# A change to a kernel

A Trainium2 kernel in Tile for eight cores. Each change is traced through the code before it is run; then its result is given, and at the end why.

## The inputs

From the reference program:

~~~python
kernel_name = 'mk_sandwich_d1_jaxref_r8_2fe901'
~~~

The reference program's inputs, by name, type and shape, before any split over the cores:

~~~text
L0_attn_x: bfloat16 [1, 2048, 128]
L0_attn_Wq: bfloat16 [128, 128]
L0_attn_Wk: bfloat16 [128, 128]
L0_attn_Wv: bfloat16 [128, 128]
L0_attn_gq: bfloat16 [8]
L0_attn_gk: bfloat16 [8]
L0_attn_Wo: bfloat16 [128, 128]
L0_attn_bo: bfloat16 [128]
L0_attn_ln_w: bfloat16 [128]
L0_attn_ln_b: bfloat16 [128]
L0_ffn_ln_gamma: bfloat16 [128]
L0_ffn_ln_beta: bfloat16 [128]
L0_ffn_router_w: bfloat16 [128, 8]
L0_ffn_gate_up_w: bfloat16 [8, 128, 1024]
L0_ffn_down_w: bfloat16 [8, 512, 128]
L0_ffn_shared_gate_up_w: bfloat16 [128, 256]
L0_ffn_shared_down_w: bfloat16 [128, 128]
~~~

## The kernel

This version passes the check below.

~~~python
import math
import numpy as np
import concourse.bass as bass
import concourse.tile as tile
from concourse import mybir
F32 = mybir.dt.float32
BF16 = mybir.dt.bfloat16
F16 = mybir.dt.float16
ACT = mybir.ActivationFunctionType
ALU = mybir.AluOpType
AX = mybir.AxisListType
NCORES = 8
D = 128
H = 16
HD = 8
TOK = 256
NT = TOK // 128
THRESH = 0.29514
SHARP = 15.0
EPS = 1e-5
E = 8
F = 512
FC = F // 128
SIG10 = 1.0 / (1.0 + math.exp(-10.0))
SIGM10 = 1.0 / (1.0 + math.exp(10.0))
ALL = [list(range(NCORES))]
GROUPS = [(0, 0), (0, 64), (1, 0), (1, 64)]
M = 64
HPM = 128 // M
def input_shard_spec():
    return {"L0_attn_x": (None, ("core_a", "core_b", "hbm"), None)}
def kernel(tc, ins, outs):
    nc = tc.nc
    out = outs[0]
    pid = nc.vector.partition_id()
    NG = len(GROUPS)
    eye = np.eye(128, dtype=np.float16)
    hm = np.zeros((128, H, 32), np.float16)
    for p in range(128):
        hm[p, p // HD, :] = 1.0
    rep = np.zeros((128, 128), np.float16)
    for p in range(128):
        rep[p % HD, p] = 1.0
    iot = np.tile(np.arange(E, dtype=np.float16), (128, 1))
    cen = (np.eye(128) - 1.0 / 128.0).astype(np.float16)
    eye_d = nc.inline_tensor(eye, name="eye_table")
    c16_d = nc.inline_tensor(np.concatenate([rep, hm.reshape(128, -1), iot, cen], axis=1), name="c16_table")
    pos = np.zeros((128, HPM), np.float32)
    for p in range(128):
        pos[p, (p // HD) % HPM] = 1.0
    c32 = np.concatenate([pos, np.full((128, 1), math.sqrt(EPS * D)), np.eye(128)[:, :2], np.ones((128, M))], axis=1).astype(np.float32)
    c32_d = nc.inline_tensor(c32, name="c32_table")
    with (
        tc.sbuf_pool(name="const", bufs=1) as cst,
        tc.sbuf_pool(name="work", bufs=2) as wk,
        tc.sbuf_pool(name="sig", bufs=7) as sgp,
        tc.psum_pool(name="ps_s", bufs=3) as ps_s,
        tc.psum_pool(name="ps_m", bufs=1) as ps_m,
        tc.sbuf_pool(name="gath", bufs=1) as gp,
        tc.manual_schedule(engines={mybir.EngineType.PE, mybir.EngineType.Activation, mybir.EngineType.DVE, mybir.EngineType.Pool}),
    ):
        x_sb = cst.tile([128, NT, D], BF16, name="x_sb")
        nc.sync.dma_start(out=x_sb[:], in_=ins["L0_attn_x"][0].rearrange("(n p) d -> p n d", p=128))
        ident = cst.tile([128, 128], F16, name="ident")
        nc.scalar.dma_start(out=ident[:], in_=eye_d[:])
        wall = cst.tile([128, 3, D], BF16, name="wall")
        nc.sync.dma_start(out=wall[:, 1, :], in_=ins["L0_attn_Wk"][:, :])
        nc.scalar.dma_start(out=wall[:, 0, :], in_=ins["L0_attn_Wq"][:, :])
        lnwb = cst.tile([128, 2], BF16, name="lnwb")
        nc.sync.dma_start(out=lnwb[:, 0:1], in_=ins["L0_attn_ln_w"][:].rearrange("(p o) -> p o", o=1))
        nc.sync.dma_start(out=lnwb[:, 1:2], in_=ins["L0_attn_ln_b"][:].rearrange("(p o) -> p o", o=1))
        consts = cst.tile([128, 256 + H * 32 + E], F16, name="consts")
        nc.sync.dma_start(out=consts[:], in_=c16_d[:])
        nc.sync.dma_start(out=wall[:, 2, :], in_=ins["L0_attn_Wv"][:, :])
        rep_t = consts[0:HD, 0:128]
        hmask = consts[:, 128 : 128 + H * 32].rearrange("p (h q) -> p h q", h=H)
        iota = consts[:, 128 + H * 32 : 128 + H * 32 + E]
        cen_t = consts[:, 128 + H * 32 + E :]
        g8 = cst.tile([HD, 2], BF16, name="g8")
        nc.gpsimd.dma_start(out=g8[:, 0:1], in_=ins["L0_attn_gq"][:].rearrange("(p o) -> p o", o=1))
        nc.gpsimd.dma_start(out=g8[:, 1:2], in_=ins["L0_attn_gk"][:].rearrange("(p o) -> p o", o=1))
        mhalf = cst.tile([128, 1], F32, name="mhalf")
        nc.gpsimd.memset(mhalf[:], -0.5)
        ones = cst.tile([128, 512], F16, name="ones")
        nc.vector.memset(ones[:], 1.0)
        mine = gp.tile([128, 2 * TOK], F16, name="mine")
        every = gp.tile([128, NCORES, 2 * TOK], F16, name="every")
        fin = gp.tile([128, NT, D], BF16, name="fin")
        evs = [gp.tile([M, NCORES, D], BF16, name=f"ev{g}") for g, (n, p0) in enumerate(GROUPS)]
        ccm = tc.collective(replica_groups=ALL, shared_outs=[every[:]] + [e[:] for e in evs], sems=1 + NG)
        cc = ccm.__enter__()
        warm = wk.tile([128, 1], F32, name="warm")
        nc.scalar.activation(out=warm[:], in_=ones[:, 0:1], func=ACT.Sqrt)
        idle_ps = ps_m.tile([128, 512], F32, name="idle_ps", tag="acc")
        def keep_warm(k, ps=None):
            for _ in range(k):
                nc.tensor.matmul(idle_ps[:] if ps is None else ps, lhsT=ones[:, 0:128], rhs=ones[:], start=True, stop=True, skip_group_check=True)
        keep_warm(7)
        st = wk.tile([128, NT, 6], F32, name="st")
        mv = cst.tile([128, NT, 2], F32, name="mv")
        xch = wk.tile([128, NT, D], F16, name="xch")
        for n in range(NT):
            nc.vector.bn_stats(out=st[:, n, :], in_=x_sb[:, n, :])
        for n in range(NT):
            nc.vector.bn_aggr(out=mv[:, n, :], in_=st[:, n, :])
        va = wk.tile([128, 2, NT], F32, name="va")
        nc.vector.tensor_scalar(out=va[:, 1, :], in0=mv[:, :, 1], scalar1=1.0 + EPS, scalar2=EPS * EPS, op0=ALU.mult, op1=ALU.add)
        nc.vector.tensor_scalar(out=va[:, 0, :], in0=mv[:, :, 1], scalar1=EPS, scalar2=None, op0=ALU.add)
        sd = wk.tile([128, 2, NT], F32, name="sd")
        nc.scalar.activation(out=sd[:], in_=va[:], func=ACT.Sqrt)
        rs = cst.tile([128, 2, NT], F32, name="rs")
        nc.vector.reciprocal(out=rs[:], in_=sd[:])
        for n in range(NT):
            nc.vector.tensor_scalar(out=xch[:, n, :], in0=x_sb[:, n, :], scalar1=mv[:, n, 0:1], scalar2=rs[:, 1, n : n + 1], op0=ALU.subtract, op1=ALU.mult)
        rv = wk.tile([128, NT], F32, name="rv")
        nc.vector.tensor_tensor(out=rv[:], in0=rs[:, 0, :], in1=sd[:, 1, :], op=ALU.mult)
        xT_ps = ps_s.tile([128, NT, 128], F16, name="xT_ps", tag="s")
        xT = wk.tile([128, NT, 128], F16, name="xT")
        xTs = wk.tile([128, NT, 128], F16, name="xTs")
        for n in range(NT):
            nc.tensor.transpose(xT_ps[:, n, :], xch[:, n, :], ident[:])
        keep_warm(1)
        for n in range(NT):
            nc.vector.tensor_scalar(out=xTs[:, n, :], in0=xT_ps[:, n, :], scalar1=lnwb[:, 0:1], scalar2=lnwb[:, 1:2], op0=ALU.mult, op1=ALU.add)
        nc.scalar.copy(out=xT[:], in_=xT_ps[:])
        qk_ps = ps_s.tile([128, NT, 512], F32, name="qk_ps", tag="s")
        for n in range(NT):
            nc.tensor.matmul(qk_ps[:, n, 0 : 2 * D], lhsT=xTs[:, n, :], rhs=wall[:, 0:2, :], start=True, stop=True)
        vg_ps = ps_s.tile([128, 2, 512], F32, name="vg_ps", tag="s")
        for n in range(NT):
            nc.tensor.matmul(vg_ps[:, 0, n * D : (n + 1) * D], lhsT=xT[:, n, :], rhs=wall[:, 2, :], start=True, stop=True)
        nc.tensor.matmul(vg_ps[:, 0, NT * D : NT * D + 2], lhsT=rep_t, rhs=g8[:], start=True, stop=True)
        gcol = cst.tile([128, 2], F32, name="gcol")
        keep_warm(4)
        qT = cst.tile([128, TOK], F16, name="qT")
        sq = wk.tile([128, NT, 2 * H, HD], F32, name="sq")
        ss = wk.tile([128, NT, 2 * H], F32, name="ss")
        nrm = wk.tile([128, NT, 2 * H], F32, name="nrm")
        rn = wk.tile([128, NT, 2 * H], F32, name="rn")
        qkh = wk.tile([128, NT, 2 * H, HD], F16, name="qkh")
        dummy = wk.tile([128, 1], F32, name="dummy")
        qmg = [cst.tile([128, H, M], F16, name=f"qm{g}") for g, (n, p0) in enumerate(GROUPS)]
        def make_qm(g, h0, h1):
            n, p0 = GROUPS[g]
            m = M
            a = m // 32
            nc.vector.tensor_tensor(
                out=qmg[g][:, h0:h1, :].rearrange("p h (a q) -> p h a q", q=32),
                in0=qT[:, n * 128 + p0 : n * 128 + p0 + m].rearrange("p (o a q) -> p o a q", o=1, q=32).to_broadcast([128, h1 - h0, a, 32]),
                in1=hmask[:, h0:h1, :].unsqueeze(2).to_broadcast([128, h1 - h0, a, 32]),
                op=ALU.mult,
            )
        v_sb = wk.tile([128, NT, D], F32, name="v_sb")
        bd = cst.tile([128, 2, H, HD], F16, name="bd")
        def l2_scale(n):
            nc.vector.scalar_tensor_tensor(
                out=qkh[:, n],
                in0=rn[:, n, :].unsqueeze(2).to_broadcast([128, 2 * H, HD]),
                scalar=1e12,
                in1=qk_ps[:, n, 0 : 2 * D].rearrange("p (h d) -> p h d", d=HD),
                op0=ALU.min,
                op1=ALU.mult,
            )
        def l2_transpose(n):
            qkT_ps = (ps_s if n else ps_m).tile([128, 2, 128], F16, name="qkT_ps", tag="s" if n else "m")
            for t in (0, 1):
                nc.tensor.transpose(qkT_ps[:, t, :], qkh[:, n, t * H : (t + 1) * H, :].rearrange("p h d -> p (h d)"), ident[:])
            return qkT_ps
        def l2_copy(n, qkT_ps):
            nc.vector.tensor_copy(out=qT[:, n * 128 : (n + 1) * 128], in_=qkT_ps[:, 0, :])
            nc.vector.tensor_copy(out=mine[:, n * 128 : (n + 1) * 128], in_=qkT_ps[:, 1, :])
        for n in range(NT):
            nc.scalar.activation(out=sq[:, n].rearrange("p a b -> p (a b)"), in_=qk_ps[:, n, 0 : 2 * D], func=ACT.Square)
            nc.vector.tensor_reduce(out=ss[:, n, :], in_=sq[:, n], axis=AX.X, op=ALU.add)
        nc.scalar.copy(out=gcol[:], in_=vg_ps[:, 0, NT * D : NT * D + 2])
        for n in range(NT):
            nc.scalar.activation(out=nrm[:, n, :], in_=ss[:, n, :], func=ACT.Sqrt)
        nc.scalar.activation(out=dummy[:], in_=nrm[:, NT - 1, 0:1], func=ACT.Sigmoid)
        for n in range(NT):
            nc.vector.reciprocal(out=rn[:, n, :], in_=nrm[:, n, :])
            l2_scale(n)
        t_ps = [l2_transpose(n) for n in range(NT)]
        keep_warm(2)
        l2_copy(0, t_ps[0])
        make_qm(0, 0, 8)
        make_qm(0, 8, 16)
        l2_copy(1, t_ps[1])
        make_qm(1, 0, 8)
        make_qm(1, 8, 16)
        for n in range(NT):
            nc.scalar.activation(out=v_sb[:, n, :], in_=vg_ps[:, 0, n * D : (n + 1) * D], func=ACT.Copy, scale=rv[:, n : n + 1])
        for t in (1, 0):
            nc.gpsimd.tensor_scalar(out=bd[:, t], in0=hmask[:, :, 0:HD], scalar1=gcol[:, t : t + 1], scalar2=None, op0=ALU.mult)
        flags = {"started": False}
        accs = {}
        kv = [mine] + [None] * (NCORES - 1)
        def unit_list(g, js):
            m = M
            kts = [(j, n) for j in js for n in range(NT)]
            cols = [(j, n, c) for j, n in kts for c in range(0, H * m, 512)]
            return [(g, cols[i : i + 2]) for i in range(0, len(cols), 2)]
        def emit_s(u):
            g, cols = u
            ps = ps_s.tile([128, 2, 512], F32, name="s_ps", tag="s")
            q = qmg[g][:].rearrange("p h q -> p (h q)")
            for k, (j, n, c) in enumerate(cols):
                nc.tensor.matmul(ps[:, k, :], lhsT=kv[j][:, n * 128 : (n + 1) * 128], rhs=q[:, c : c + 512], start=True, stop=True)
            return ps
        def emit_sig(ps):
            sg = sgp.tile([128, 2, 512], F16, name="sg")
            nc.scalar.activation(out=sg[:], in_=ps[:], func=ACT.Sigmoid, bias=-SHARP * THRESH, scale=SHARP)
            return sg
        def emit_av(u, sg):
            g, cols = u
            m = M
            w = HD * (128 // m)
            acc = accs["acc"]
            for k, (j, n, c) in enumerate(cols):
                for b in range(4):
                    i = c // 128 + b
                    nc.tensor.matmul(
                        acc[:, g, i * w : (i + 1) * w],
                        lhsT=sg[:, k, b * 128 : (b + 1) * 128],
                        rhs=kv[j][:, TOK + n * 128 + i * w : TOK + n * 128 + (i + 1) * w],
                        start=not flags["started"],
                        stop=True,
                        skip_group_check=True,
                    )
                    flags["started"] = True
        EARLY = 4
        sched = []
        for g in range(EARLY):
            sched += [(u, False) for u in unit_list(g, [0])]
        NEARLY = len(sched)
        for g in range(NG):
            us = unit_list(g, range(0 if g >= EARLY else 1, NCORES))
            sched += [(u, i == len(us) - 1) for i, u in enumerate(us)]
        pend = []
        def push_s(i):
            u, last = sched[i]
            pend.append((u, emit_sig(emit_s(u)), last))
        push_s(0)
        push_s(1)
        for n in range(NT):
            nc.tensor.matmul(vg_ps[:, 1, n * D : (n + 1) * D], lhsT=mine[:, n * 128 : (n + 1) * 128], rhs=bd[:, 1].rearrange("p h d -> p (h d)"), start=True, stop=True)
        nc.vector.tensor_tensor(out=mine[:, TOK:], in0=vg_ps[:, 1, 0 : NT * D], in1=v_sb[:].rearrange("p n d -> p (n d)"), op=ALU.mult)
        inc = cc.remote_dma_broadcast_einops(every[:], mine[:], remote_sem=cc.sems[0], repeat="R p f -> S p R f")
        cc.wait_inc(cc.sems[0], inc, acquire=[every[:]])
        accs["acc"] = ps_m.tile([128, NG, D], F32, name="acc", tag="acc")
        make_qm(2, 0, H)
        make_qm(3, 0, H)
        for i in range(2, NEARLY):
            push_s(i)
            if len(pend) > 3:
                pu, psg, pl = pend.pop(0)
                emit_av(pu, psg)
        last_copy = None
        for j in range(1, NCORES):
            t = cst.tile([128, 2 * TOK], F16, name=f"kv{j}")
            last_copy = nc.vector.tensor_copy(out=t[:], in_=every[:, bass.ds((pid + j) % NCORES, 1), :].rearrange("p o f -> p (o f)"))
            kv[j] = t
        def later(d):
            tc.add_manual_dep(d.ins, last_copy.ins.name, mybir.DependencyInfo(mybir.DependencyClass.Sync, mybir.DependencyReason.DATA), reason="after the gather")
        def load(shape, src, name, dt=BF16):
            t = cst.tile(shape, dt, name=name)
            later(nc.sync.dma_start(out=t[:], in_=src))
            return t
        wo = load([128, D], ins["L0_attn_Wo"][:, :], "wo")
        c32_t = load([128, HPM + 3 + M], c32_d[:], "c32", F32)
        bob = load([128, D], ins["L0_attn_bo"][:].partition_broadcast(128), "bob")
        gbb = cst.tile([128, 2], BF16, name="gbb")
        later(nc.sync.dma_start(out=gbb[:, 0:1], in_=ins["L0_ffn_ln_gamma"][:].rearrange("(p o) -> p o", o=1)))
        later(nc.sync.dma_start(out=gbb[:, 1:2], in_=ins["L0_ffn_ln_beta"][:].rearrange("(p o) -> p o", o=1)))
        rw = load([128, E], ins["L0_ffn_router_w"][:, :], "rw")
        sgu = load([128, 256], ins["L0_ffn_shared_gate_up_w"][:, :], "sgu")
        sdn = load([128, D], ins["L0_ffn_shared_down_w"][:, :], "sdn")
        guw = cst.tile([128, E, 2 * F], BF16, name="guw")
        dnw = cst.tile([128, E, FC, D], BF16, name="dnw")
        for e in range(E):
            later(nc.sync.dma_start(out=guw[:, e, :], in_=ins["L0_ffn_gate_up_w"][e]))
            later(nc.sync.dma_start(out=dnw[:, e, :, :], in_=ins["L0_ffn_down_w"][e].rearrange("(c p) d -> p c d", p=128)))
        gMg = []
        xc = cst.tile([128, NT, D], F32, name="xc")
        var1 = cst.tile([128, NT], F32, name="var1")
        boc = cst.tile([128, D + 1], F32, name="boc")
        woc = cst.tile([128, D], F16, name="woc")
        bo16 = cst.tile([2, D + 1], F16, name="bo16")
        acc = accs["acc"]
        todo = []
        TO = {
            ("PE", "DVE"): 0.2, ("PE", "ACT"): 0.2, ("ACT", "PE"): 0.18, ("ACT", "DVE"): 0.15, ("DVE", "PE"): 0.16, ("DVE", "ACT"): 0.14,
            ("DVE", "DVE"): 0.12, ("POOL", "DVE"): 0.08, ("ACT", "POOL"): 0.05, ("ACT", "ACT"): 0.05,
        }
        now = {"crit": False}
        class Tile:
            def __init__(self):
                self.readers = []
                self.t = None
        class Op:
            def __init__(self, eng, dur, prio, fn, deps=(), ring=None, bank=None, reads=(), acc=None, reserve=0, after=0.0, kind=None):
                self.eng, self.dur, self.prio, self.fn = eng, dur, prio, fn
                self.deps = list(deps)
                self.ring, self.bank, self.acc, self.reserve, self.after, self.kind = ring, bank, acc, reserve, after, kind
                self.start, self.end, self.crit = None, None, now["crit"]
                for t in reads:
                    t.readers.append(self)
                todo.append(self)
        class Done:
            def __init__(self, eng, end):
                self.eng, self.end, self.start = eng, end, end
        def T(*args, **kw):
            return wk.tile(*args, bufs=1, **kw)
        def f_xc():
            for n in range(NT):
                nc.vector.tensor_scalar(out=xc[:, n, :], in0=x_sb[:, n, :], scalar1=mv[:, n, 0:1], scalar2=None, op0=ALU.subtract)
            nc.vector.tensor_scalar(out=var1[:], in0=mv[:, :, 1], scalar1=1.0 + EPS, scalar2=1.0 + EPS + EPS * EPS, op0=ALU.mult, op1=ALU.add)
        def f_wo():
            wom = wk.tile([128, 2], F32, name="wom")
            nc.vector.tensor_reduce(out=wom[:, 0:1], in_=wo[:], axis=AX.X, op=ALU.add)
            nc.vector.tensor_reduce(out=wom[:, 1:2], in_=bob[:], axis=AX.X, op=ALU.add)
            nc.vector.tensor_scalar(out=wom[:], in0=wom[:], scalar1=1.0 / D, scalar2=None, op0=ALU.mult)
            nc.vector.tensor_scalar(out=woc[:], in0=wo[:], scalar1=wom[:, 0:1], scalar2=None, op0=ALU.subtract)
            nc.vector.tensor_scalar(out=boc[:, 0:D], in0=bob[:], scalar1=wom[:, 1:2], scalar2=None, op0=ALU.subtract)
            nc.vector.tensor_copy(out=boc[:, D:], in_=c32_t[:, HPM : HPM + 1])
        def f_bo():
            nc.vector.tensor_copy(out=bo16[:], in_=boc[0:2])
            bo32 = wk.tile([2, D + 1], F32, name="bo32")
            nc.vector.tensor_tensor(out=bo32[:], in0=boc[0:2], in1=bo16[:], op=ALU.subtract)
            nc.vector.tensor_scalar(out=bo32[:], in0=bo32[:], scalar1=c32_t[0:2, HPM + 2 : HPM + 3], scalar2=None, op0=ALU.mult)
            nc.vector.scalar_tensor_tensor(out=bo16[:], in0=bo16[:], scalar=c32_t[0:2, HPM + 1 : HPM + 2], in1=bo32[:], op0=ALU.mult, op1=ALU.add)
        o_xc = Op("DVE", 0.5, 5, f_xc)
        o_wo = Op("DVE", 1.3, 5, f_wo, after=4.5)
        o_bo = Op("DVE", 1.2, 5, f_bo, [o_wo])
        def gate_ops(g):
            n, p0 = GROUPS[g]
            b, v = Tile(), {}
            def mm():
                v["ps"] = ps_m.tile([128, M], F32, name="gt_ps", tag="m")
                nc.tensor.matmul(v["ps"][:], lhsT=bd[:, 0].rearrange("p h d -> p (h d)"), rhs=qT[:, n * 128 + p0 : n * 128 + p0 + M], start=True, stop=True)
            def mask():
                gM = cst.tile([128, HPM, M], F32, name=f"gM{g}")
                for hh in range(HPM):
                    nc.vector.tensor_scalar(out=gM[:, hh, :], in0=v["ps"][:], scalar1=c32_t[:, hh : hh + 1], scalar2=None, op0=ALU.mult)
                gMs[g] = gM
            gMs = gM_of
            o = Op("PE", 0.05, 4, mm, [o_bo], bank=b)
            return Op("DVE", 0.4, 5, mask, [o], reads=[b])
        gM_of = {}
        o_gM = [gate_ops(g) for g in range(NG)]
        o_s, o_sig, o_av, last_av = [], [], [], {}
        st = {}
        def unit_ops(i):
            u, last = sched[i]
            r = Tile()
            def fs():
                st["s", i] = emit_s(u)
            def fsig():
                st["g", i] = emit_sig(st.pop(("s", i)))
            o_s.append(Op("PE", 0.53, 1.5, fs, o_s[-1:], ring=r, kind="S"))
            deps = [o_s[-1]] + o_sig[-1:]
            if len(o_sig) + len(pend) >= 7:
                deps.append(o_av[len(o_sig) + len(pend) - 7])
            o_sig.append(Op("ACT", 0.904, 3, fsig, deps, reads=[r], kind="sig"))
            o_av.append(Op("PE", 0.2, 5, lambda: emit_av(u, st.pop(("g", i))), [o_sig[-1], o_av[-1]], acc="w", reserve=int(last), kind="av"))
            if last:
                last_av[u[0]] = o_av[-1]
        for k, (u, sg, last) in enumerate(pend):
            o_av.append(Op("PE", 0.2, 5, lambda u=u, sg=sg: emit_av(u, sg), [Done("ACT", 0.3 + 0.904 * k)] + o_av[-1:], acc="w", kind="av"))
        for i in range(NEARLY, len(sched)):
            unit_ops(i)
        be = 128 // M
        batches = [[E]] + [list(range(i, i + be)) for i in range(0, E, be)]
        NB = len(batches)
        ws = [len(es) * (FC if es[0] < E else 1) * M for es in batches]
        def rest(g):
            tail = now["crit"] = g == NG - 1
            n, p0 = GROUPS[g]
            m = M
            P = slice(p0, p0 + m)
            pc = -0.5 - 0.05 * g
            pm = 3.0 + 0.3 * g if g >= NG - 1 else 0.55
            v = {}
            def f_cg():
                v["cg"] = T([128, D], F16, name="cg", tag=f"cg{g}")
                nc.vector.tensor_copy(out=v["cg"][:], in_=acc[:, g, :])
                nc.vector.memset(acc[:, g, 0:m], 0.0)
            def f_cT():
                v["cT_ps"] = ps_m.tile([128, 128], F16, name="cT_ps", tag="m")
                nc.tensor.transpose(v["cT_ps"][:], v["cg"][:], ident[:])
            def f_gm():
                v["cT"] = T([128, HPM, m], F16, name="cT", tag=f"cT{g}")
                nc.vector.tensor_tensor(out=v["cT"][:], in0=v["cT_ps"][:].rearrange("p (a b) -> p a b", a=HPM), in1=gM_of[g][:], op=ALU.mult)
            def f_amm():
                v["s"] = T([128, 2], F32, name="s12", tag=f"s12{g}")
                v["junk"] = T([128, 2, D + 1], F32, name="junk", tag=f"junk{g}")
                a_ps = v["a"] = v["a_ps"] = ps_m.tile([128, D + 1], F32, name="a_ps", tag="m")
                if tail:
                    nc.tensor.matmul(a_ps[P, :], lhsT=ones[0:2, 0:m], rhs=bo16[:], start=True, stop=False)
                for hh in range(HPM):
                    nc.tensor.matmul(a_ps[P, 0:D], lhsT=v["cT"][:, hh, :], rhs=woc[:], start=hh == 0 and not tail, stop=hh == HPM - 1)
            def f_a():
                a = v["a"] = T([128, D + 1], F32, name="a", tag=f"a{g}")
                nc.gpsimd.memset(a[P, D:], math.sqrt(EPS * D))
                nc.vector.tensor_tensor(out=a[P, 0:D], in0=v["a_ps"][P, 0:D], in1=boc[P, 0:D], op=ALU.add)
            def f_s1():
                a, s = v["a"], v["s"]
                if tail:
                    nc.scalar.activation(out=v["junk"][P, 0], in_=a[P], func=ACT.Square, scale=1.0 / math.sqrt(D), accum_out=s[P, 0:1])
                else:
                    nc.vector.scalar_tensor_tensor(out=v["junk"][P, 0], in0=a[P], scalar=1.0 / D, in1=a[P], op0=ALU.mult, op1=ALU.mult, accum_out=s[P, 0:1])
            def f_s2():
                nc.vector.scalar_tensor_tensor(
                    out=v["junk"][P, 1, 0:D], in0=v["a"][P, 0:D], scalar=2.0 * (1.0 + EPS) / D, in1=xc[P, n, :], op0=ALU.mult, op1=ALU.mult, accum_out=v["s"][P, 1:2]
                )
            def f_r1():
                v["r1"] = T([128, 1], F32, name="r1", tag=f"r1{g}")
                nc.gpsimd.tensor_tensor(out=v["r1"][P], in0=v["s"][P, 0:1], in1=mhalf[P], op=ALU.pow)
            def f_v2():
                r1 = v["r1"]
                v2 = v["v2"] = T([128, 2], F32, name="v2", tag=f"v2{g}")
                nc.vector.scalar_tensor_tensor(out=v2[P, 0:1], in0=r1[P], scalar=-EPS * (1.0 + EPS), in1=v["s"][P, 1:2], op0=ALU.mult, op1=ALU.add)
                nc.vector.scalar_tensor_tensor(out=v2[P, 1:2], in0=v2[P, 0:1], scalar=r1[P], in1=var1[P, n : n + 1], op0=ALU.mult, op1=ALU.add)
            def f_r2():
                v["r2"] = T([128, 1], F32, name="r2", tag=f"r2{g}")
                nc.gpsimd.tensor_tensor(out=v["r2"][P], in0=v["v2"][P, 1:2], in1=mhalf[P], op=ALU.pow)
            def f_x1c():
                v["x1c"] = T([128, D], F32, name="x1c", tag=f"x1c{g}")
                nc.vector.scalar_tensor_tensor(out=v["x1c"][P], in0=v["a"][P, 0:D], scalar=v["r1"][P], in1=xc[P, n, :], op0=ALU.mult, op1=ALU.add)
            def f_xb():
                v["xb"] = T([128, D], F16, name="xb", tag=f"xb{g}")
                nc.vector.tensor_scalar(out=v["xb"][P], in0=v["x1c"][P], scalar1=v["r2"][P], scalar2=None, op0=ALU.mult)
            def f_bTmm():
                v["bT_ps"] = ps_m.tile([128, 128], F16, name="bT_ps", tag="m")
                nc.tensor.transpose(v["bT_ps"][:, :m], v["xb"][P], ident[P, p0 : p0 + m])
            def f_bT():
                v["bT"] = T([128, 128], F16, name="bT", tag=f"bT{g}")
                nc.vector.tensor_scalar(out=v["bT"][:, :m], in0=v["bT_ps"][:, :m], scalar1=gbb[:, 0:1], scalar2=gbb[:, 1:2], op0=ALU.mult, op1=ALU.add)
            def f_l():
                l_ps = ps_m.tile([128, 256], F32, name="l_ps", tag="m")
                v["l_ps"] = l_ps[:, 0:E]
                nc.tensor.matmul(v["l_ps"][P], lhsT=v["bT"][:, :m], rhs=rw[:], start=True, stop=True)
                gu = v["shared"] = l_ps[:, 128:256].rearrange("p (a q) -> p a q", a=2)
                gus[0] = (gu[:, 0, :], gu[:, 1, :])
                for i in range(2):
                    nc.tensor.matmul(gu[:, i, :], lhsT=sgu[:, i * 128 : (i + 1) * 128], rhs=v["bT"][:, :m], start=True, stop=True)
            def f_mx():
                v["mx"] = T([128, 8], F32, name="mx", tag=f"mx{g}")
                nc.vector.max(out=v["mx"][P], in_=v["l_ps"][P])
            def f_ix():
                ix = T([128, 8], mybir.dt.uint32, name="ix", tag=f"ix{g}")
                nc.vector.max_index(out=ix[P], in_max=v["mx"][P], in_values=v["l_ps"][P])
                e12 = v["e12"] = T([128, 3, E], F32, name="e12", tag=f"e12{g}")
                nc.vector.tensor_tensor(
                    out=e12[P, 0:2], in0=iota[P].unsqueeze(1).to_broadcast([m, 2, E]), in1=ix[P, 0:2].unsqueeze(2).to_broadcast([m, 2, E]), op=ALU.is_equal
                )
                nc.vector.tensor_tensor(out=e12[P, 2], in0=e12[P, 0], in1=e12[P, 1], op=ALU.subtract)
            def f_w2():
                mx = v["mx"]
                w2 = v["w2"] = T([128, 1], F32, name="w2", tag=f"w2{g}")
                nc.scalar.activation(out=w2[P], in_=mx[P, 1:2], func=ACT.Sigmoid, bias=mx[P, 0:1], scale=-1.0)
            def f_cm():
                v["comb"] = T([128, E], F16, name="comb", tag=f"comb{g}")
                e12 = v["e12"]
                nc.vector.scalar_tensor_tensor(out=v["comb"][P], in0=e12[P, 2], scalar=v["w2"][P], in1=e12[P, 1], op0=ALU.mult, op1=ALU.add)
            def f_cb():
                cb = v["cb"] = ps_m.tile([128, 512], F32, name="cb", tag="m")
                for e in range(E):
                    nc.tensor.matmul(
                        cb[:, e * m : (e + 1) * m], lhsT=v["comb"][P, e : e + 1].to_broadcast([m, 128]), rhs=ident[P, p0 : p0 + m], start=True, stop=True
                    )
            e0 = E // 2 if tail else 0
            def f_cbs():
                v["cbs"] = T([128, e0, m], F16, name="cbs")
                nc.scalar.copy(out=v["cbs"][:].rearrange("p e q -> p (e q)"), in_=v["cb"][:, : e0 * m])
            def f_combT():
                v["combT"] = T([128, E, m], F16, name="bTc", tag=f"bTc{g}")
                nc.vector.tensor_tensor(
                    out=v["combT"][:, e0:],
                    in0=v["cb"][:, e0 * m : E * m].rearrange("p (e q) -> p e q", q=m),
                    in1=v["bT"][:, :m].rearrange("p (o q) -> p o q", o=1).to_broadcast([128, E - e0, m]),
                    op=ALU.mult,
                )
            gus, gks, gcs, ps, sgs, hs = {}, {}, {}, {}, {}, {}
            bk = [Tile() for _ in range(6)]
            cg = Op("DVE", 0.28, 0, f_cg, [last_av[g]], acc="r", reserve=-1)
            cT = Op("PE", 0.07, 1, f_cT, [cg], bank=bk[0])
            gm = Op("DVE", 0.2, pc, f_gm, [cT, o_gM[g]], reads=[bk[0]])
            amm = Op("PE", 0.25 if tail else 0.13, 1, f_amm, [gm], bank=bk[1])
            a = amm if tail else Op("DVE", 0.2, pc, f_a, [amm], reads=[bk[1]])
            s1 = Op("ACT" if tail else "DVE", 0.25 if tail else 0.2, pc, f_s1, [a, amm], reads=[bk[1]] if tail else [])
            s2 = Op("DVE", 0.2, pc, f_s2, [a, amm] + ([s1] if tail else []), reads=[bk[1]] if tail else [])
            r1 = Op("POOL", 0.5, 0, f_r1, [s1])
            v2 = Op("DVE", 0.33, pc, f_v2, [r1, s2])
            x1c = Op("DVE", 0.27, pc + 0.05, f_x1c, [r1, v2], reads=[bk[1]] if tail else [])
            r2 = Op("POOL", 0.5, 0, f_r2, [v2])
            xb = Op("DVE", 0.2, pc, f_xb, [r2, x1c])
            bTm = Op("PE", 0.05, 1, f_bTmm, [xb], bank=bk[2])
            bT = Op("DVE", 0.22, pc, f_bT, [bTm], reads=[bk[2]])
            lm = Op("PE", 0.14, 1, f_l, [bT], bank=bk[3])
            mx = Op("DVE", 0.08, pc, f_mx, [lm], reads=[bk[3]])
            ix = Op("DVE", 0.45, pc, f_ix, [mx], reads=[bk[3]])
            w2 = Op("ACT", 0.19, 0, f_w2, [mx])
            cm = Op("DVE", 0.08, pc, f_cm, [ix, w2])
            cb = Op("PE", 0.27, 1, f_cb, [cm], bank=bk[4])
            combT = Op("DVE", 0.33 if tail else 0.6, pc, f_combT, [cb], reads=[bk[4]])
            if tail:
                cbs = Op("ACT", 0.27, 0, f_cbs, [cb], reads=[bk[4]])
            def gu_mm(k, half):
                for i, e in enumerate(batches[k]):
                    for f in range(FC):
                        o = (i * FC + f) * m
                        w0 = half * F + f * 128
                        rhs = v["combT"][:, e, :m] if half and e >= e0 else v["bT"][:, :m]
                        nc.tensor.matmul(gus[k][half][:, o : o + m], lhsT=guw[:, e, w0 : w0 + 128], rhs=rhs, start=True, stop=True)
            def gate_and_up(k):
                t = ps_s.tile([128, 2, 512], F32, name="gu_ps", tag="s")
                gus[k] = (t[:, 0, :], t[:, 1, :])
                gu_mm(k, 0)
                gu_mm(k, 1)
            def pair_mm(k, half):
                t = ps_s.tile([128, 2, 512], F32, name="gu_ps", tag="s")
                for i in range(2):
                    gus.setdefault(k + i, [None, None])[half] = t[:, i, :]
                    gu_mm(k + i, half)
            def shared_copy():
                gk = T([128, 2, m], F16, name="gsh", tag=f"gsh{g}")
                nc.scalar.copy(out=gk[:], in_=v["shared"])
                gks[0, 0], gks[0, 1] = gk[:, 0, :], gk[:, 1, :]
            def act_copy(k, half):
                gks[k, half] = T([128, ws[k]], BF16 if half else F16, name="gk", tag=f"gk{g}{k}{half}")
                nc.scalar.copy(out=gks[k, half][:, : ws[k]], in_=gus[k][half][:, : ws[k]])
            parts = [[k] for k in range(NB)] if tail else [list(range(0, 1 + NB // 2)), list(range(1 + NB // 2, NB))]
            part_of, off, wp = {}, {}, []
            for i, part in enumerate(parts):
                o = 0
                for k in part:
                    part_of[k], off[k] = i, o
                    o += ws[k]
                wp.append(o)
            def cut(ts, k):
                return ts[part_of[k]][:, off[k] : off[k] + ws[k]]
            def clip_part(k):
                i, w = part_of[k], ws[k]
                if i not in gcs:
                    gcs[i] = T([128, wp[i]], F16, name="gc", tag=f"gc{g}{i}")
                    ps[i] = T([128, wp[i]], BF16, name="p", tag=f"p{g}{i}")
                src = gks[k, 0][:, :w] if (k, 0) in gks else gus[k][0][:, :w]
                nc.vector.tensor_scalar(out=cut(gcs, k), in0=src, scalar1=-10.0, scalar2=10.0, op0=ALU.max, op1=ALU.min)
            def sigma(i):
                sgs[i] = T([128, wp[i]], F16, name="sgm", tag=f"sgm{g}{i}")
                nc.scalar.activation(out=sgs[i][:], in_=gcs[i][:], func=ACT.Sigmoid)
            def p_part(k):
                w = ws[k]
                nc.vector.tensor_tensor(out=cut(ps, k), in0=cut(gcs, k), in1=gks[k, 1][:, :w] if (k, 1) in gks else gus[k][1][:, :w], op=ALU.mult)
            def weigh(i):
                (k,) = parts[i]
                a = batches[k][0]
                sv = sgs[i][:].rearrange("p (e f q) -> p e f q", f=FC, q=m)
                nc.vector.tensor_tensor(out=sv, in0=sv, in1=v["cbs"][:, a : a + be].unsqueeze(2).to_broadcast([128, be, FC, m]), op=ALU.mult)
            def h_part(i):
                hs[i] = T([128, wp[i]], BF16, name="h", tag=f"h{g}{i}")
                nc.vector.tensor_tensor(out=hs[i][:], in0=ps[i][:], in1=sgs[i][:], op=ALU.mult)
            yT_ps = acc[:, g, 0:m]
            def y_mm(k):
                es = batches[k]
                nf = FC if es[0] < E else 1
                for i, e in enumerate(es):
                    for f in range(nf):
                        o = (i * nf + f) * m
                        nc.tensor.matmul(
                            yT_ps, lhsT=dnw[:, e, f, :] if e < E else sdn[:], rhs=cut(hs, k)[:, o : o + m], start=False, stop=True, skip_group_check=True
                        )
            ys, prev, gcd, pd = [], [], {}, {}
            gts, upd = {0: (lm, bk[3])}, {0: (lm, bk[3])}
            if tail:
                for k, half in ((1, 0), (1, 1), (3, 0), (3, 1)):
                    r = Tile()
                    late = half and batches[k][0] >= e0
                    prev = [Op("PE", 0.54, 2, lambda k=k, half=half: pair_mm(k, half), prev + [combT if late else bT], ring=r, kind="gu")]
                    (upd if half else gts).update({k: (prev[0], r), k + 1: (prev[0], r)})
            for k in range(NB):
                c0, c1 = (g, k, 0) in BY_ACT, (g, k, 1) in BY_ACT
                big = k > 0
                if big and not tail:
                    r = Tile()
                    prev = [Op("PE", 0.53, 1.4, lambda k=k: gate_and_up(k), [combT] + prev, ring=r, kind="gu")]
                    gts[k] = upd[k] = (prev[0], r)
                (src, r0), (up, r1) = gts[k], upd[k]
                if tail and not big:
                    c0 = c1 = True
                    up = src = Op("ACT", 0.17, 0.5, shared_copy, [src, ix], reads=[r0])
                else:
                    if c0:
                        src = Op("ACT", 0.48, 2, lambda k=k: act_copy(k, 0), [src], reads=[r0])
                    if c1:
                        up = Op("ACT", 0.48, 2, lambda k=k: act_copy(k, 1), [up], reads=[r1])
                gcd[k] = Op("DVE", (0.2 if c0 else 0.6) if big else 0.14, pm if big or tail else pc, lambda k=k: clip_part(k), [src] if big else [src, ix], reads=[] if c0 else [r0])
                pd[k] = Op("DVE", (0.34 if c1 else 0.6) if big else 0.14, pm + 0.1 if big or tail else pc, lambda k=k: p_part(k), [gcd[k], up], reads=[] if c1 else [r1])
                part = parts[part_of[k]]
                if all(kk in pd for kk in part):
                    i = part_of[k]
                    n1 = wp[i] / 512
                    sg = Op("ACT", 0.09 + 0.43 * n1, 1, lambda i=i: sigma(i), [gcd[kk] for kk in part])
                    if tail and big and batches[k][0] < e0:
                        sg = Op("DVE", 0.34, pm - 0.05, lambda i=i: weigh(i), [sg, cbs])
                    h = Op("DVE", 0.07 + 0.27 * n1, pm - 0.1, lambda i=i: h_part(i), [pd[kk] for kk in part] + [sg])
                    for kk in part:
                        ys.append(Op("PE", 0.27 if kk else 0.04, 4, lambda kk=kk: y_mm(kk), [h, cg] + ys[-1:], acc="w", reserve=int(len(ys) == NB - 1)))
            def f_yT():
                v["yT"] = T([128, 128], F16, name="yT", tag=f"yT{g}")
                nc.vector.tensor_copy(out=v["yT"][:, :m], in_=yT_ps)
            slot = g == NG - 2
            def f_fmm():
                if slot:
                    nc.vector.memset(acc[:, 0, :], 0.0)
                    v["f_ps"] = acc[:, 0, :]
                    return
                f_ps = v["f_ps"] = ps_m.tile([128, D + 1], F32, name="f_ps", tag="m")
                if tail:
                    nc.tensor.matmul(f_ps[P, D:], lhsT=c32_t[0:1, HPM + 3 :], rhs=c32_t[0:1, HPM : HPM + 1], start=True, stop=True, skip_group_check=True)
            def f_fmm2():
                nc.tensor.matmul(v["f_ps"][P, 0:D], lhsT=v["yT"][:, :m], rhs=cen_t, start=not slot, stop=True, skip_group_check=True)
            def f_f():
                f = v["f"] = T([128, D + 1], F32, name="f", tag=f"f{g}")
                nc.gpsimd.memset(f[P, D:], math.sqrt(EPS * D))
                nc.vector.tensor_copy(out=f[P, 0:D], in_=v["f_ps"][P, 0:D])
            def f_s3():
                s3 = v["s3"] = T([128, 1], F32, name="s3", tag=f"s3{g}")
                junk2 = T([128, D + 1], F32, name="junk2", tag=f"junk2{g}")
                if tail:
                    f = v["f"] = v["f_ps"]
                    nc.scalar.activation(out=junk2[P], in_=f[P], func=ACT.Square, scale=1.0 / math.sqrt(D), accum_out=s3[P])
                else:
                    f = v["f"]
                    nc.vector.scalar_tensor_tensor(out=junk2[P], in0=f[P], scalar=1.0 / D, in1=f[P], op0=ALU.mult, op1=ALU.mult, accum_out=s3[P])
            def f_r3():
                v["r3"] = T([128, 1], F32, name="r3", tag=f"r3{g}")
                nc.gpsimd.tensor_tensor(out=v["r3"][P], in0=v["s3"][P], in1=mhalf[P], op=ALU.pow)
            def f_xr():
                v["xr"] = T([128, D], F32, name="xr", tag=f"xr{g}")
                nc.gpsimd.tensor_scalar(out=v["xr"][P], in0=v["x1c"][P], scalar1=mv[P, n, 0:1], scalar2=None, op0=ALU.add)
            def f_fin():
                if not tail:
                    fr = T([128, D], F32, name="fr", tag="fr")
                    nc.gpsimd.tensor_scalar(out=fr[P], in0=v["f"][P, 0:D], scalar1=v["r3"][P], scalar2=None, op0=ALU.mult)
                    nc.gpsimd.tensor_tensor(out=fin[P, n, :], in0=fr[P], in1=v["xr"][P], op=ALU.add)
                    return
                nc.vector.scalar_tensor_tensor(out=fin[P, n, :], in0=v["f"][P, 0:D], scalar=v["r3"][P], in1=v["xr"][P], op0=ALU.mult, op1=ALU.add)
            def f_out():
                ev = evs[g]
                k = cc.remote_dma_broadcast_einops(ev[:], fin[P, n, :], remote_sem=cc.sems[1 + g], repeat="R p f -> S p R f")
                cc.wait_inc(cc.sems[1 + g], k, acquire=[ev[:]])
                nc.sync.dma_start(out=out[0].rearrange("(r t) d -> t r d", r=NCORES)[n * 128 + p0 : n * 128 + p0 + m], in_=ev[:])
            yT = Op("DVE", 0.13, 0.5, f_yT, [ys[-1]], acc="r", reserve=0 if slot else -1)
            if slot:
                fm = Op("DVE", 0.15, 4, f_fmm, [yT_of[0], cg], acc="r")
                fm2 = Op("PE", 0.12, 0, f_fmm2, [yT, fm], acc="w")
                f = Op("DVE", 0.2, 0.5, f_f, [fm2], acc="r", reserve=-1)
            else:
                fm = Op("PE", 0.05, 1, f_fmm, [ys[-1]], bank=bk[5])
                fm2 = Op("PE", 0.12, 1, f_fmm2, [yT, fm])
            yT_of[g] = yT
            if tail:
                s3 = Op("ACT", 0.25, 0, f_s3, [fm2], reads=[bk[5]])
            else:
                if not slot:
                    f = Op("DVE", 0.2, 3, f_f, [fm2], reads=[bk[5]])
                s3 = Op("DVE", 0.2, 3, f_s3, [f])
            r3 = Op("POOL", 0.5, 1, f_r3, [s3])
            xr = Op("POOL", 0.4, 4.5, f_xr, [x1c])
            o_fin = Op("DVE" if tail else "POOL", 0.27 if tail else 1.0, 3, f_fin, [r3, xr], reads=[bk[5]] if tail else [])
            Op("POOL", 1.0, 2, f_out, [o_fin])
        BY_ACT = {(2, 3, 0), (2, 4, 0), (3, 1, 0), (3, 2, 0), (3, 3, 0), (3, 4, 0), (3, 2, 1)}
        yT_of = {}
        for g in range(NG - 1):
            rest(g)
        warm_ps = []
        warm_on = Op("PE", 0.01, 2.5, lambda: warm_ps.append(ps_s.tile([128, 2, 512], F32, name="warm_ps", tag="s")), o_s[-1:], ring=Tile(), kind="warm")
        rest(NG - 1)
        free = {"PE": 0.0, "ACT": 2.1, "DVE": 0.2, "POOL": 0.0}
        rings = []
        for k in range(3):
            t = Tile()
            t.readers.append(Done("ACT", 0.3 + 0.904 * k))
            rings.append(t)
        banks = [Tile()]
        state = {"gu": Tile(), "pe": 0.0, "dve": 0.0, "res": 0, "since": 9, "nsig": len(o_sig)}
        def ready(o):
            t = o.after
            for d in o.deps:
                if d.end is None:
                    return None
                t = max(t, d.end + TO.get((d.eng, o.eng), 0.0))
            if state["nsig"] > 0 and o.kind not in ("S", "sig", "av"):
                t += {"ACT": 0.5, "PE": 0.25}.get(o.eng, 0.0)
            for tile, pool, back in ((o.ring, rings, 3), (o.bank, banks, 1)):
                if tile is not None:
                    for d in pool[-back].readers:
                        if d.end is None:
                            return None
                        t = max(t, d.end + 0.1)
            if o.acc == "w":
                if state["res"] and o.prio:
                    return None
                t = max(t, state["dve"] + 0.17)
            elif o.acc == "r":
                t = max(t, state["pe"] + 0.2)
            if o.kind == "gu" and state["nsig"] > 0:
                if state["since"] < 2:
                    return None
                for d in state["gu"].readers:
                    if d.end is None:
                        return None
                    t = max(t, d.end - 0.7)
            return t
        def rank(o):
            return o.prio + (0 if o.crit or state["nsig"] else 1)
        def wait(o, other):
            d = rank(o) - rank(other)
            return (0.6 if d > 0 and other.crit and not o.crit and not state["nsig"] else 0.4 if d > 0.9 else 0.1) * o.dur
        order = []
        while todo:
            best = {}
            for o in todo:
                t = ready(o)
                if t is None:
                    continue
                t = max(t, free[o.eng])
                best.setdefault(o.eng, []).append((t, o))
            pick = None
            for eng, c in best.items():
                t0, o0 = min(c, key=lambda x: (x[0], rank(x[1])))
                t1, o1 = min([x for x in c if x[0] <= t0 + wait(o0, x[1])], key=lambda x: (rank(x[1]), x[0]))
                if pick is None or t1 < pick[0]:
                    pick = (t1, o1)
            t, o = pick
            o.start, o.end = t, t + o.dur
            free[o.eng] = o.end
            todo.remove(o)
            order.append(o)
            if o.ring is not None:
                rings.append(o.ring)
                state["since"] = 0 if o.kind == "gu" else state["since"] + 1
                if o.kind == "gu":
                    state["gu"] = o.ring
            if o.bank is not None:
                banks.append(o.bank)
            if o.kind == "sig":
                state["nsig"] -= 1
            if o.acc == "w":
                state["pe"] = max(state["pe"], o.end)
            elif o.acc == "r":
                state["dve"] = max(state["dve"], o.end)
            state["res"] += o.reserve
        pe, ring_left = 0.0, 3
        for o in sorted(order, key=lambda o: o.start):
            if o.eng == "PE":
                if warm_ps and ring_left > 0 and o.ring is None:
                    for _ in range(int(0.5 * (o.start - pe) / 0.055)):
                        nc.tensor.matmul(warm_ps[0][:, 0, 0:128], lhsT=ones[:, 0:128], rhs=ones[:, 0:128], start=True, stop=True, skip_group_check=True)
                pe = o.end
            if warm_ps and o.ring is not None:
                ring_left -= 1
            o.fn()
        ccm.__exit__(None, None, None)
~~~

## The check

Each version is built for the chip and then run in the instruction-level simulator with its race detector on. The run must end, and the outputs must be finite and agree with the reference within bounds. A version can fail by a data race, a semaphore race, a deadlock, NaN or inf, wrong values, a read of memory that it has not written, or a refusal by the build. The simulator fills memory that was never written with NaN and refuses most reads of bytes that still belong to an earlier tile. Tile gives a tile its slot at its first write; tiles of one tag take their slots in the order in which the code first writes them, while other ready work may be reordered; a deadlock over slots is found when the kernel is built.

## Change 1, to the kernel above

~~~diff
--- before.py
+++ after.py
@@ -27,6 +27,22 @@
 GROUPS = [(0, 0), (0, 64), (1, 0), (1, 64)]
 M = 64
 HPM = 128 // M
+ORDER = [
+    11, 14, 15, 17, 12, 20, 23, 18, 13, 1, 2, 26, 21, 16, 19, 24, 22, 29, 27, 32, 25, 35, 3, 30, 33, 4, 38, 36, 41, 5, 28, 31, 44, 6, 7, 34, 39, 8, 42,
+    47, 37, 50, 40, 9, 45, 48, 51, 43, 46, 53, 56, 49, 10, 54, 59, 52, 55, 62, 182, 57, 60, 183, 58, 65, 184, 185, 61, 186, 68, 63, 66, 187, 71, 64, 69,
+    67, 0, 72, 189, 74, 188, 77, 70, 190, 80, 75, 191, 192, 193, 78, 194, 73, 195, 83, 196, 81, 86, 76, 84, 197, 199, 87, 79, 198, 82, 203, 89, 204,
+    200, 92, 201, 90, 93, 95, 85, 88, 202, 205, 206, 96, 91, 98, 207, 94, 101, 99, 97, 235, 102, 104, 107, 100, 208, 105, 103, 209, 210, 110, 106, 236,
+    108, 237, 216, 109, 111, 217, 218, 113, 238, 112, 239, 116, 240, 211, 212, 241, 119, 114, 242, 243, 117, 115, 122, 244, 245, 213, 219, 214, 120,
+    123, 118, 125, 121, 220, 246, 247, 128, 124, 221, 222, 248, 215, 249, 131, 223, 126, 224, 129, 250, 251, 134, 252, 256, 127, 132, 130, 257, 253,
+    254, 137, 225, 140, 255, 226, 135, 258, 259, 138, 133, 141, 143, 227, 260, 228, 229, 144, 136, 146, 147, 139, 149, 150, 261, 152, 153, 230, 288,
+    142, 289, 269, 262, 145, 263, 232, 148, 290, 264, 231, 155, 156, 291, 158, 270, 335, 271, 292, 159, 161, 272, 293, 151, 154, 265, 294, 233, 273,
+    157, 266, 295, 162, 164, 275, 160, 267, 296, 165, 167, 274, 297, 298, 299, 268, 276, 300, 301, 170, 168, 277, 302, 285, 303, 171, 173, 305, 278,
+    176, 234, 304, 309, 279, 310, 163, 280, 281, 179, 306, 282, 166, 174, 307, 177, 169, 172, 283, 308, 175, 284, 286, 180, 178, 181, 311, 344, 345,
+    346, 314, 347, 312, 315, 348, 349, 313, 350, 322, 317, 323, 351, 353, 326, 316, 352, 324, 327, 354, 355, 287, 325, 356, 357, 328, 330, 318, 365,
+    375, 358, 319, 329, 366, 360, 359, 331, 383, 369, 376, 382, 367, 320, 321, 390, 332, 361, 333, 377, 370, 407, 362, 384, 391, 378, 340, 364, 396,
+    334, 371, 336, 363, 385, 379, 337, 397, 338, 386, 380, 368, 372, 373, 393, 374, 398, 343, 381, 387, 399, 392, 388, 394, 339, 400, -17, 389, 395,
+    401, 341, 403, 402, -4, 404, 405, 406, 408, 409, 342,
+]
 def input_shard_spec():
     return {"L0_attn_x": (None, ("core_a", "core_b", "hbm"), None)}
 def kernel(tc, ins, outs):
@@ -488,9 +504,9 @@
             amm = Op("PE", 0.25 if tail else 0.13, 1, f_amm, [gm], bank=bk[1])
             a = amm if tail else Op("DVE", 0.2, pc, f_a, [amm], reads=[bk[1]])
             s1 = Op("ACT" if tail else "DVE", 0.25 if tail else 0.2, pc, f_s1, [a, amm], reads=[bk[1]] if tail else [])
-            s2 = Op("DVE", 0.2, pc, f_s2, [a, amm] + ([s1] if tail else []), reads=[bk[1]] if tail else [])
+            s2 = Op("DVE", 0.2, pc, f_s2, [a, amm, o_xc] + ([s1] if tail else []), reads=[bk[1]] if tail else [])
             r1 = Op("POOL", 0.5, 0, f_r1, [s1])
-            v2 = Op("DVE", 0.33, pc, f_v2, [r1, s2])
+            v2 = Op("DVE", 0.33, pc, f_v2, [r1, s2, o_xc])
             x1c = Op("DVE", 0.27, pc + 0.05, f_x1c, [r1, v2], reads=[bk[1]] if tail else [])
             r2 = Op("POOL", 0.5, 0, f_r2, [v2])
             xb = Op("DVE", 0.2, pc, f_xb, [r2, x1c])
@@ -677,89 +693,11 @@
         warm_ps = []
         warm_on = Op("PE", 0.01, 2.5, lambda: warm_ps.append(ps_s.tile([128, 2, 512], F32, name="warm_ps", tag="s")), o_s[-1:], ring=Tile(), kind="warm")
         rest(NG - 1)
-        free = {"PE": 0.0, "ACT": 2.1, "DVE": 0.2, "POOL": 0.0}
-        rings = []
-        for k in range(3):
-            t = Tile()
-            t.readers.append(Done("ACT", 0.3 + 0.904 * k))
-            rings.append(t)
-        banks = [Tile()]
-        state = {"gu": Tile(), "pe": 0.0, "dve": 0.0, "res": 0, "since": 9, "nsig": len(o_sig)}
-        def ready(o):
-            t = o.after
-            for d in o.deps:
-                if d.end is None:
-                    return None
-                t = max(t, d.end + TO.get((d.eng, o.eng), 0.0))
-            if state["nsig"] > 0 and o.kind not in ("S", "sig", "av"):
-                t += {"ACT": 0.5, "PE": 0.25}.get(o.eng, 0.0)
-            for tile, pool, back in ((o.ring, rings, 3), (o.bank, banks, 1)):
-                if tile is not None:
-                    for d in pool[-back].readers:
-                        if d.end is None:
-                            return None
-                        t = max(t, d.end + 0.1)
-            if o.acc == "w":
-                if state["res"] and o.prio:
-                    return None
-                t = max(t, state["dve"] + 0.17)
-            elif o.acc == "r":
-                t = max(t, state["pe"] + 0.2)
-            if o.kind == "gu" and state["nsig"] > 0:
-                if state["since"] < 2:
-                    return None
-                for d in state["gu"].readers:
-                    if d.end is None:
-                        return None
-                    t = max(t, d.end - 0.7)
-            return t
-        def rank(o):
-            return o.prio + (0 if o.crit or state["nsig"] else 1)
-        def wait(o, other):
-            d = rank(o) - rank(other)
-            return (0.6 if d > 0 and other.crit and not o.crit and not state["nsig"] else 0.4 if d > 0.9 else 0.1) * o.dur
-        order = []
-        while todo:
-            best = {}
-            for o in todo:
-                t = ready(o)
-                if t is None:
-                    continue
-                t = max(t, free[o.eng])
-                best.setdefault(o.eng, []).append((t, o))
-            pick = None
-            for eng, c in best.items():
-                t0, o0 = min(c, key=lambda x: (x[0], rank(x[1])))
-                t1, o1 = min([x for x in c if x[0] <= t0 + wait(o0, x[1])], key=lambda x: (rank(x[1]), x[0]))
-                if pick is None or t1 < pick[0]:
-                    pick = (t1, o1)
-            t, o = pick
-            o.start, o.end = t, t + o.dur
-            free[o.eng] = o.end
-            todo.remove(o)
-            order.append(o)
-            if o.ring is not None:
-                rings.append(o.ring)
-                state["since"] = 0 if o.kind == "gu" else state["since"] + 1
-                if o.kind == "gu":
-                    state["gu"] = o.ring
-            if o.bank is not None:
-                banks.append(o.bank)
-            if o.kind == "sig":
-                state["nsig"] -= 1
-            if o.acc == "w":
-                state["pe"] = max(state["pe"], o.end)
-            elif o.acc == "r":
-                state["dve"] = max(state["dve"], o.end)
-            state["res"] += o.reserve
-        pe, ring_left = 0.0, 3
-        for o in sorted(order, key=lambda o: o.start):
-            if o.eng == "PE":
-                if warm_ps and ring_left > 0 and o.ring is None:
-                    for _ in range(int(0.5 * (o.start - pe) / 0.055)):
-                        nc.tensor.matmul(warm_ps[0][:, 0, 0:128], lhsT=ones[:, 0:128], rhs=ones[:, 0:128], start=True, stop=True, skip_group_check=True)
-                pe = o.end
-            if warm_ps and o.ring is not None:
-                ring_left -= 1
-            o.fn()
+        assert sorted(k for k in ORDER if k >= 0) == list(range(len(todo)))
+        for k in ORDER:
+            if k >= 0:
+                todo[k].fn()
+            else:
+                for _ in range(-k):
+                    nc.tensor.matmul(warm_ps[0][:, 0, 0:128], lhsT=ones[:, 0:128], rhs=ones[:, 0:128], start=True, stop=True, skip_group_check=True)
         ccm.__exit__(None, None, None)
~~~

### Trace

1. The diff, hunk by hunk.
- Hunk 1 adds a literal list `ORDER`. It touches no memory itself.
- Hunk 2 adds `o_xc` to the dependency lists of `s2` and `v2`. These read `xc` and `var1`.
- Hunk 3 removes the time-model scheduler and its loop. An assert and a walk over `todo[k].fn()` replace it, with negative entries issuing warm matmuls. This decides the emission order for PSUM tag "m" (1 slot), ring "s" (3 slots), the `sg` ring (7 slots) and the `acc` bank.

2. Numbering of `todo`, which is no longer consumed.
- `o_xc`, `o_wo`, `o_bo` are 0, 1, 2. The gate pairs are 3 to 10.
- Eight early units are pushed and popped down to three, so the pending AVs are 11 to 13.
- Each g gives 7·2·2 = 28 columns, or 14 units; 56 units take 14 to 181, with S_i = 14+3i, sig_i = 15+3i, av_i = 16+3i.
- `rest(0)` has 53 ops, 182 to 234. `rest(1)` is 235 to 287.
- `rest(2)` has two extra ACT copies, 288 to 342. `warm_on` is 343.
- The tail is 344 to 409 (365 to 368 are the pair matmuls).

The total is 410. The list's largest entry is 409, and the walks below meet the indices once each, so the assert agrees.

3. Is `xc` written before its first read? The list has `67, 0, 72, 189, 74, 188`, so 0 precedes s2 (188) and v2 (190). The later groups come after. The added dependencies have no reader left, since `ready` is gone; they change nothing.

4. Ring "s": does any tile take a slot before the reader of the tile three back is emitted?
- First trips: S3 (23) needs sig0 (15), emitted. S4 (26) needs sig1 (18), emitted.
- First mix: S25, S26, S27, then 205. 205 needs sig25 (90), emitted. S28 (98) needs 93 and S29 (101) needs 96. S30 (104) needs 206 and 207, both before it.
- Middle: the sequence is S45, 261, S46, 269, S47, S48, S49, 272. S47 (155) needs 262 and 263; S49 (161) needs 270 and 271; 272 needs sig47 (156). S52 (170) needs 273 and 274. All stand earlier.
- End: 311, 314, 322 need 174, 177, 180. 326 needs 312 and 313. 365 needs 315 and 316. 366 needs 323 and 325. 367 needs 327 and 329. 368 needs 375 and 382. The warm tile, first written at -17, needs 377 and 383. All are emitted earlier.

So the emission order is itself an order in which every slot becomes free.

5. Tag "m" with a single slot. The first writes run 3, 5, 7, 9, 183, 185, 194, 196, 201, 236, 238, 247, 249, 254, 228, 289, 291, 300, 302, 281, 307, 345, 347, 355, 357, 362, 403.
- 227 only calls `tile()`; its first write is 228, and no other "m" write comes between them.
- lm0 (196) is read by 197, 198, 203, 204, all before 201.
- lm1 (249) is read by 250, 251, 256, 257, then 254 is emitted.
- 228 is read by 229, before 289.
- 302 is read by 303, 304, 309, 310, before 281. 281 is read by 282, before 307; 307 by 308, before 345.
- In the tail 347 is read by 348, 349 and 352, all before 355. 357 is read by 358, 359, 369, before 362. 362 is read by 364 and 363, before 403.

No cycle over the slot appears.

6. The `sg` ring: sig_i reuses the slot of av_{i-7} (sig4 that of pending AV 11). Sig7 (36) comes after av0 (16); sig46 (153) after av39 (133); sig52 (171) after av45 (151); sig55 (180) after av48 (160). It closes.

7. The accumulator bank. `acc` is 4·128·4 = 2048 bytes, one bank.
- cg0 (182) follows av13 (55); cg1 (235) follows av27 (97); cg2 (288) follows av41 (139); cg3 (344) follows av55 (181).
- Each cg zeroes `acc[:, g, 0:m]` before its y matmuls, which use `start=False`. The Trainium skill's page on PSUM states that VectorE writes leave the written bits alone, and that a zero seed is right whether the bit is set or clear.
- Could the memset 335 of `acc[:, 0, :]` erase a live value? yT0 (226) has copied it, after the last y matmul of group 0 (225). 336 comes later and nothing else writes that slice.
- No later matmul in this bank has `start=True`, so no bits are cleared under a running sum. Engine clashes within the bank are ordered by the dependency tracking, which treats overlap by bank.

8. Are Python values and tiles produced before use?
- Group 0: h0 (212) follows 204, 207, 210, 211; 223 follows 218, 221, 222. y order is 213, 214, 215, 224, 225, then 226.
- Group 1: 264 follows 256, 259, 262; 276 follows 271, 274, 275; 277, 278, 279, 281 in turn.
- Group 2: 317 follows 309, 312, 315; 318 follows 316; 330 follows 324 and 328; 331 follows 325 and 329. y is 319, 320, 321, 332, 333, then 334.
- Tail: 366 covers experts 0 to 3, below `e0` = 4, so it reads `bT` (356), ready. 368 covers 4 to 7 and reads `combT` (363), ready. 379 follows 364 and 378; 387 follows 386. 394 follows 392 and 393; 400 follows 398 and 399. y is 374, 381, 389, 395, 401.
- Gate masks 4, 6, 8, 10 precede 184, 237, 290, 346.

9. Warm matmuls: is `warm_ps[0]` present at -17? 343 stands before it. The target is the warm tile alone, with `ones` as operands. No later ring tile waits for that slot, and the -4 writes the same tile on the same engine.

10. The broadcasts: 234 follows 233; 287 follows 286; 409 follows 408; 342 follows 341. Now group 3's goes out before group 2's. Each has its own `cc.sems[1 + g]` and `evs[g]`, and all eight cores run the same list, so a Pool wait in `f_out` cannot meet a core in another order. `fin` slices are disjoint by P and n.

11. Removed waits: the scheduler held only modelled times. No semaphore line went with it; real ordering comes from the tile accesses, and DMA loads are still tied by `later`. `o_wo`'s `after=4.5` was a time estimate; `f_wo` still depends on the loads it reads.

12. Weighing. The riskiest places are the single "m" slot around 227/228 and 280/281 and the ring at 365 to 368. Both close because every reader of the displaced tile is listed earlier (229 before 289, 310 before 281, 382 before 368). `ORDER` is a permutation that respects each dependency traced. The forecast is a pass, with the residue in parts of the collective's code that the lines do not print.

Verdict before the run: it passes the check (chance of passing: 92 in 100).

### Result

The version passed the check.

## Why change 1 passed

A near version read memory that it had not written, or went out of bounds:

~~~text
concourse.bass_interp.WorkerFailure: Worker process crashed during simulation: 1 (exit code 1), 2 (exit code 1), 3 (exit code 1), 4 (exit code 1), 5 (exit code 1), 6 (exit code 1), 7 (exit code 1), 8 (exit code 1)
Worker 1 raised RuntimeError: Attempt to read data for sbuf tensor xc_375 (id: 69) accessed memory that's uninitialized
(The other workers' errors are in this exception's `raised`, and on stderr.)
~~~

From that version to this one:

~~~diff
--- before.py
+++ after.py
@@ -29,18 +29,18 @@
 HPM = 128 // M
 ORDER = [
-    14, 17, 15, 20, 11, 12, 23, 18, 1, 13, 21, 26, 24, 29, 16, 27, 19, 32, 22, 25, 30, 35, 33, 28, 2, 3, 31, 38, 36, 41, 34, 4, 44, 39, 42, 5, 37, 47,
-    40, 6, 45, 7, 48, 43, 50, 51, 8, 53, 46, 54, 56, 9, 49, 10, 57, 52, 59, 55, 62, 182, 60, 183, 65, 184, 58, 185, 68, 63, 61, 66, 71, 64, 69, 186,
-    188, 67, 74, 72, 77, 70, 73, 80, 75, 187, 189, 190, 191, 78, 192, 193, 81, 194, 83, 76, 84, 195, 79, 196, 86, 197, 89, 198, 199, 82, 203, 200, 87,
-    90, 204, 92, 201, 93, 95, 85, 88, 96, 202, 0, 205, 91, 98, 94, 99, 206, 101, 207, 102, 97, 104, 105, 235, 107, 236, 108, 208, 237, 238, 209, 110,
-    100, 111, 211, 216, 239, 103, 210, 113, 106, 114, 116, 109, 112, 240, 217, 241, 218, 242, 243, 244, 119, 219, 115, 245, 212, 117, 246, 122, 213,
-    220, 120, 222, 118, 247, 248, 121, 125, 123, 249, 221, 250, 252, 214, 128, 215, 251, 256, 131, 253, 257, 254, 126, 129, 134, 132, 223, 124, 255,
-    224, 258, 259, 135, 225, 260, 137, 138, 127, 130, 140, 143, 261, 227, 226, 133, 262, 141, 263, 146, 136, 228, 139, 144, 269, 147, 288, 229, 149,
-    289, 270, 290, 142, 271, 264, 150, 152, 291, 145, 155, 153, 292, 293, 294, 158, 295, 265, 156, 296, 272, 159, 148, 297, 266, 273, 298, 285, 299,
-    267, 161, 151, 274, 275, 154, 162, 300, 301, 268, 164, 302, 167, 230, 232, 157, 276, 303, 304, 165, 309, 310, 277, 278, 170, 305, 168, 279, 280,
-    281, 306, 335, 173, 171, 174, 282, 160, 307, 283, 231, 233, 308, 176, 179, 311, 163, 312, 177, 166, 180, 284, 169, 172, 313, 175, 178, 181, 344,
-    314, 286, 345, 322, 346, 315, 316, 347, 348, 350, 323, 349, 351, 326, 353, 327, 324, 317, 352, 328, 354, 329, 355, 330, 356, 365, 375, 357, 325,
-    318, 366, 331, 319, 358, 376, 382, 320, 321, 359, 367, 360, 234, 340, 377, 332, 361, 378, 343, 333, 369, 383, 287, -3, 362, 370, 396, 390, 384, 371,
-    334, 372, 385, 364, 386, 363, -3, 336, 337, 397, 373, 391, 379, 338, 393, 380, 368, 398, 339, 387, 392, 388, 394, 399, 374, 400, -10, 381, -17, 389,
-    395, 401, 341, 403, 407, 342, 402, -4, 404, 405, 406, 408, 409,
+    11, 14, 15, 17, 12, 20, 23, 18, 13, 1, 2, 26, 21, 16, 19, 24, 22, 29, 27, 32, 25, 35, 3, 30, 33, 4, 38, 36, 41, 5, 28, 31, 44, 6, 7, 34, 39, 8, 42,
+    47, 37, 50, 40, 9, 45, 48, 51, 43, 46, 53, 56, 49, 10, 54, 59, 52, 55, 62, 182, 57, 60, 183, 58, 65, 184, 185, 61, 186, 68, 63, 66, 187, 71, 64, 69,
+    67, 0, 72, 189, 74, 188, 77, 70, 190, 80, 75, 191, 192, 193, 78, 194, 73, 195, 83, 196, 81, 86, 76, 84, 197, 199, 87, 79, 198, 82, 203, 89, 204,
+    200, 92, 201, 90, 93, 95, 85, 88, 202, 205, 206, 96, 91, 98, 207, 94, 101, 99, 97, 235, 102, 104, 107, 100, 208, 105, 103, 209, 210, 110, 106, 236,
+    108, 237, 216, 109, 111, 217, 218, 113, 238, 112, 239, 116, 240, 211, 212, 241, 119, 114, 242, 243, 117, 115, 122, 244, 245, 213, 219, 214, 120,
+    123, 118, 125, 121, 220, 246, 247, 128, 124, 221, 222, 248, 215, 249, 131, 223, 126, 224, 129, 250, 251, 134, 252, 256, 127, 132, 130, 257, 253,
+    254, 137, 225, 140, 255, 226, 135, 258, 259, 138, 133, 141, 143, 227, 260, 228, 229, 144, 136, 146, 147, 139, 149, 150, 261, 152, 153, 230, 288,
+    142, 289, 269, 262, 145, 263, 232, 148, 290, 264, 231, 155, 156, 291, 158, 270, 335, 271, 292, 159, 161, 272, 293, 151, 154, 265, 294, 233, 273,
+    157, 266, 295, 162, 164, 275, 160, 267, 296, 165, 167, 274, 297, 298, 299, 268, 276, 300, 301, 170, 168, 277, 302, 285, 303, 171, 173, 305, 278,
+    176, 234, 304, 309, 279, 310, 163, 280, 281, 179, 306, 282, 166, 174, 307, 177, 169, 172, 283, 308, 175, 284, 286, 180, 178, 181, 311, 344, 345,
+    346, 314, 347, 312, 315, 348, 349, 313, 350, 322, 317, 323, 351, 353, 326, 316, 352, 324, 327, 354, 355, 287, 325, 356, 357, 328, 330, 318, 365,
+    375, 358, 319, 329, 366, 360, 359, 331, 383, 369, 376, 382, 367, 320, 321, 390, 332, 361, 333, 377, 370, 407, 362, 384, 391, 378, 340, 364, 396,
+    334, 371, 336, 363, 385, 379, 337, 397, 338, 386, 380, 368, 372, 373, 393, 374, 398, 343, 381, 387, 399, 392, 388, 394, 339, 400, -17, 389, 395,
+    401, 341, 403, 402, -4, 404, 405, 406, 408, 409, 342,
 ]
 def input_shard_spec():
@@ -505,7 +505,7 @@
             a = amm if tail else Op("DVE", 0.2, pc, f_a, [amm], reads=[bk[1]])
             s1 = Op("ACT" if tail else "DVE", 0.25 if tail else 0.2, pc, f_s1, [a, amm], reads=[bk[1]] if tail else [])
-            s2 = Op("DVE", 0.2, pc, f_s2, [a, amm] + ([s1] if tail else []), reads=[bk[1]] if tail else [])
+            s2 = Op("DVE", 0.2, pc, f_s2, [a, amm, o_xc] + ([s1] if tail else []), reads=[bk[1]] if tail else [])
             r1 = Op("POOL", 0.5, 0, f_r1, [s1])
-            v2 = Op("DVE", 0.33, pc, f_v2, [r1, s2])
+            v2 = Op("DVE", 0.33, pc, f_v2, [r1, s2, o_xc])
             x1c = Op("DVE", 0.27, pc + 0.05, f_x1c, [r1, v2], reads=[bk[1]] if tail else [])
             r2 = Op("POOL", 0.5, 0, f_r2, [v2])
~~~

`ORDER` fixes the order in which the closures are emitted, so each tile must be written by an entry that stands before its readers. The place that could most easily break is `xc`. Only `f_xc` (index 0) writes `xc` and `var1`. No dependency that the code still reads names it, so only its place in `ORDER` puts it early. Its group-0 readers are `f_s2` (188, `in1=xc[P, n, :]`), `f_v2` (190, `var1`) and `f_x1c` (191, `xc`).

This version's list has `67, 0, 72, 189, 74, 188`, so the write is emitted before all three, and on the same engine, DVE.

The near version had `69, 186,` / `188, 67` and then `202, 0, 205`: all three readers precede 0. Its message says `xc` "accessed memory that's uninitialized". It names no instruction; 188 is the likely reader, being the first of `xc` in that list. That a read of unwritten memory is refused comes from the message and the stated check.

The `o_xc` entries added to `s2` and `v2` emit nothing here, because `deps` was read only by the removed `ready`. In the kernel before change 1 no edge protected this read: the modelled time put `o_xc` first.

On a chip the near order would read stale SBUF bytes (not run).

The trace in hindsight. The forecast was right. Step 3 decided it: it quotes `67, 0, 72, 189, 74, 188` and notes that the new dependencies are inert. Step 12 calls the "m" slot and the ring the riskiest places; the near run shows that the `xc` order of step 3 broke.

Step 2 is false in "the walks below meet the indices once each": many indices, such as 240, 293 and 405, are named in no later step. The run settles that the assert on 410 entries holds.

Step 10 is false in "a Pool wait in `f_out`": `cc.wait_inc` is called without `block_collective`, so it executes nothing; this core's later accesses to `ev` wait.

The recounted slot walks of steps 4 to 6 agree with the list, and the pass settles the slot doubts.

To carry over. When a scheduler is replaced by a fixed emission list, check for each tile that its writer's index stands before every reader's, above all for a writer that no dependency had tied to its readers.
